# Clustering-gated convolution added to images, then filtered leaky-ReLU up and down resampling

A Trainium2 kernel in raw Bass, and a series of changes to it. Each change is traced through the code, then its result is given.

The kernel runs in stages: a strided grouped convolution into `conv_dram`, k-means on the channels of the first sample, cluster means per sample, an EM mixture that yields gates, and `resample`. In `resample` there are 2,048 units of two images each, in 1,024 groups of two units, and each engine walks the same slots through `schedule`, with a hardware loop over the middle units. The sync engine loads `img` and `low`, GpSimd adds the bias, the tensor engine does the interpolation and the filter matmuls into PSUM banks, and the scalar and vector engines evacuate them. Filter products, except those of `d1`, use a high and a low float32r part. Counting semaphores such as `x_summed`, `b1_out`, `b2_mm`, `u2_mm` and `leaky_out` order every reuse of a bank or buffer, with waits computed by `cnt`.

## The inputs

The reference program's inputs, by name, type and shape:

~~~text
x: float32 [8, 512, 128, 128]
L0_conv_w_down: float32 [256, 2, 3, 3]
L0_conv_w_conv: float32 [8, 2]
L0_conv_w_up: float32 [512]
L1_conv_bias: float32 [512]
L1_conv_up_filter: float32 [12]
L1_conv_down_filter: float32 [12]
~~~

## The kernel

This version passes the check below. Parts that the changes do not touch are left out, as marked.

~~~python
from contextlib import ExitStack
import numpy as np
import concourse.bass as bass
from concourse import mybir
ALU = mybir.AluOpType
ACT = mybir.ActivationFunctionType
AX = mybir.AxisListType
F32 = mybir.dt.float32
F32R = mybir.dt.float32r
P = 128
B, CH, H, W = 8, 512, 128, 128
C = CH // 2
CB = C // P
HO, WO = H // 2, W // 2
PX = HO * WO
TAPS = 2 * 3 * 3
K, N = 8, 2
KM_ITERS, EM_ITERS = 10, 10
EPS = 1e-6
FT = 12
UH, UW = 2 * H, 2 * W
SLOPE, GAIN = 0.2, 2.0 ** 0.5
QR = 16
NQ = HO // QR
IN_ROWS = 2 * QR + 1
V_ROWS = 10
T_ROWS = QR - V_ROWS
GR = P // B
G_PX = PX // GR
UNITS = B * CH // 2
GROUPS = UNITS // 2
# ... lines 32 to 65 left out
def build(nc, x, w_down, w_conv, w_up, bias, up_filter, down_filter, consts, out):
    at = constants()[1]
    ctx = ExitStack()
    with ctx:
        def sb(name, shape, dt=F32):
            return ctx.enter_context(nc.sbuf_tensor(name, shape, dt))
        def sem(name):
            return ctx.enter_context(nc.semaphore(name))
        conv_dram = nc.dram_tensor("conv_dram", (B * C, PX), F32, kind="Internal").ap()
        mean_dram = nc.dram_tensor("mean_dram", (B, K, PX), F32, kind="Internal").ap()
        bank = [ctx.enter_context(nc.psum_tensor(f"bank{i}", [P, 512], F32)) for i in range(8)]
# ... lines 77 to 91 left out
        def const(name):
            a, b = at[name]
            return cst[:, a:b]
# ... lines 95 to 99 left out
        def convolution():
            with ExitStack() as own:
                def sb(name, shape, dt=F32):
                    return own.enter_context(nc.sbuf_tensor(name, shape, dt))
                def sem(name):
                    return own.enter_context(nc.semaphore(name))
# ... lines 106 to 117 left out
                UB = CB * NQ
# ... lines 119 to 124 left out
                def _(sp):
                    sp.dma_start(cst[:], consts[:, 0:n_small]).then_inc(small_loaded, 16)
                    with nc.allow_non_contiguous_dma(reason="a few small weights"):
                        sp.dma_start(tap_w[:], w_down.rearrange("(b c) i h w -> c b (i h w)", b=CB)).then_inc(small_loaded, 16)
                    sp.dma_start(up_f[:], up_filter.rearrange("(o t) -> o t", o=1).to_broadcast([P, FT])).then_inc(small_loaded, 16)
                    sp.dma_start(down_f[:], down_filter.rearrange("(o t) -> o t", o=1).to_broadcast([P, FT])).then_inc(small_loaded, 16)
                    sp.dma_start(w_up_all[:], w_up.rearrange("(o t) -> o t", o=1).to_broadcast([P, CH])).then_inc(small_loaded, 16)
                    sp.dma_start(wc_all[:].rearrange("p k n -> p (k n)"), w_conv.rearrange("k n -> (k n)").rearrange("(o t) -> o t", o=1).to_broadcast([P, K * N])).then_inc(small_loaded, 16)
                    for b in range(B):
                        sp.dma_start(bias_all[:, b * CH:(b + 1) * CH], bias.rearrange("(o t) -> o t", o=1).to_broadcast([P, CH])).then_inc(small_loaded, 16)
                    sp.dma_start(taps[:], consts[:, n_small:n_small + 2 * FT * UH]).then_inc(taps_loaded, 16)
                    def load(b, n, wait):
                        cb, q = n // NQ, n % NQ
                        if wait is not None:
                            sp.wait_ge(v_done, wait)
                            sp.wait_ge(t_done, wait)
                        lo = 1 if q == 0 else 0
                        src = x[bass.ds(b, 1)] if not isinstance(b, int) else x[b:b + 1]
                        src = src.rearrange("o (b c i) h w -> (o b) c i h w", b=CB, i=2)[cb]
                        sp.dma_start(rows_in[n % 2][:, :, lo:, :],
                                     src[:, :, 2 * QR * q - 1 + lo:2 * QR * (q + 1), :]).then_inc(in_loaded[n % 2], 16)
                    for n in range(UB):
                        load(0, n, n - 1 if n >= 2 else None)
                    with sp.Fori(1, B) as b:
                        for n in range(UB):
                            load(b, n, UB * b + n - 1)
                @block.vector
                def _(v):
                    v.memset(ones[:], 1.0).then_inc(ready, 1)
                    v.wait_ge(small_loaded, 16 * (6 + B))
                    v.tensor_tensor(diag[:], ident[:, None, :].to_broadcast([P, CB * TAPS, P]),
                                    tap_w[:].rearrange("p b t -> p (b t)")[:, :, None].to_broadcast([P, CB * TAPS, P]),
                                    ALU.mult).then_inc(diag_ready, 1)
                    v.wait_ge(taps_loaded, 16)
                    v.tensor_scalar(up_f[:], up_f[:], 2.0, None, ALU.mult).then_inc(ready, 1)
                    v.wait_ge(ready, 2)
                    n = 2
                    for t in range(FT):
                        for mat, f, k in ((up_t[:], up_f, 0), (down_t[:].rearrange("p j o -> p (j o)"), down_f, 1)):
                            where = taps[:, (k * FT + t) * UH:(k * FT + t + 1) * UH]
                            if t == 0:
                                v.tensor_scalar(mat, where, f[:, t:t + 1], None, ALU.mult).then_inc(ready, 1)
                            else:
                                v.wait_ge(ready, n - 1)
                                v.scalar_tensor_tensor(out=mat, in0=where, scalar=f[:, t:t + 1], in1=mat,
                                                       op0=ALU.mult, op1=ALU.add).then_inc(ready, 1)
                            n += 1
                    v.wait_ge(ready, n)
                    for full, high in ((up_t, up_h), (down_t, down_h)):
                        v.tensor_copy(high[:], full[:]).then_inc(ready, 1)
                    v.wait_ge(ready, n + 2)
                    for full, high, rest in ((up_t, up_h, up_l), (down_t, down_h, down_l)):
                        v.tensor_tensor(rest[:], full[:], high[:].bitcast(F32), ALU.subtract).then_inc(ready, 1)
                    def unit(b, n, first):
                        cb, q = n // NQ, n % NQ
                        v.wait_ge(in_loaded[n % 2], 16 * (n // 2 + 1) if first else (16 * (UB // 2)) * b + 16 * (n // 2 + 1))
                        if not (first and n < 2):
                            v.wait_ge(conv_stored[n % 2], 16 * (n // 2) if first else (16 * (UB // 2)) * b + 16 * (n // 2))
                        for s, (i, kh, kw) in enumerate(order):
                            r0 = 1 if (q == 0 and kh == 0) else 0
                            dst = conv[n % 2][:, r0:V_ROWS, (1 if kw == 0 else 0):]
                            w = tap_w[:, cb, (i * 3 + kh) * 3 + kw:(i * 3 + kh) * 3 + kw + 1]
                            src = conv_in(n, i, kh, kw, r0, V_ROWS)
                            last = s == TAPS - 1
                            if s == 0:
                                ins = v.tensor_scalar(dst, src, w, None, ALU.mult)
                            else:
                                v.wait_ge(vec_step, (TAPS - 1) * n + s if first else (TAPS - 1) * UB * b + ((TAPS - 1) * n + s))
                                ins = v.scalar_tensor_tensor(out=dst, in0=src, scalar=w, in1=dst, op0=ALU.mult, op1=ALU.add)
                            ins.then_inc(v_done if last else vec_step, 1)
                    for n in range(UB):
                        unit(0, n, True)
                    with v.Fori(1, B) as b:
                        for n in range(UB):
                            unit(b, n, False)
                @block.tensor
                def _(pe):
                    pe.wait_ge(diag_ready, 1)
                    def unit(b, n, first):
                        cb = n // NQ
                        pe.wait_ge(in_loaded[n % 2], 16 * (n // 2 + 1) if first else (16 * (UB // 2)) * b + 16 * (n // 2 + 1))
                        if not (first and n < 2):
                            pe.wait_ge(t_copied, n - 1 if first else UB * b + (n - 1))
                        acc = bank[n % 2][:, 0:T_ROWS * WO].rearrange("p (r w) -> p r w", r=T_ROWS)
                        for s, (i, kh, kw) in enumerate(order):
                            mm = pe.matmul(acc[:, :, (1 if kw == 0 else 0):],
                                           diag[:, cb * TAPS + (i * 3 + kh) * 3 + kw, :],
                                           conv_in(n, i, kh, kw, V_ROWS, QR), start=(s == 0), stop=(s == TAPS - 1),
                                           skip_group_check=True)
                        mm.then_inc(t_done, 1)
                    for n in range(UB):
                        unit(0, n, True)
                    with pe.Fori(1, B) as b:
                        for n in range(UB):
                            unit(b, n, False)
                @block.scalar
                def _(act):
                    def unit(b, n, first):
                        cb, q = n // NQ, n % NQ
                        act.wait_ge(t_done, n + 1 if first else UB * b + (n + 1))
                        if not (first and n < 2):
                            act.wait_ge(conv_stored[n % 2], 16 * (n // 2) if first else (16 * (UB // 2)) * b + 16 * (n // 2))
                        nc.scalar.activation(conv[n % 2][:, V_ROWS:, :].rearrange("p r w -> p (r w)"),
                                             bank[n % 2][:, 0:T_ROWS * WO], ACT.Copy).then_inc(t_copied, 1)
                        act.wait_ge(t_copied, n + 1 if first else UB * b + (n + 1))
                        act.wait_ge(v_done, n + 1 if first else UB * b + (n + 1))
                        rows = conv_dram[cb * P:(cb + 1) * P] if first else conv_dram[bass.ds(C * b + cb * P, P)]
                        act.dma_start(rows[:, q * QR * WO:(q + 1) * QR * WO],
                                      conv[n % 2][:].rearrange("p r w -> p (r w)")).then_inc(conv_stored[n % 2], 16)
                    for n in range(UB):
                        unit(0, n, True)
                    with act.Fori(1, B) as b:
                        for n in range(UB):
                            unit(b, n, False)
                    for i in range(2):
                        act.wait_ge(conv_stored[i], 16 * B * UB // 2)
        def clusters(soh, sohn):
            with ExitStack() as own:
                def sb(name, shape, dt=F32):
                    return own.enter_context(nc.sbuf_tensor(name, shape, dt))
                def sem(name):
                    return own.enter_context(nc.semaphore(name))
                NB = PX // P
# ... lines 248 to 298 left out
                ITERS = KM_ITERS + 1
                STEPS = 11
                block = own.enter_context(nc.Block())
                @block.sync
                def _(sp):
                    for cb in range(CB):
                        sp.dma_start(xx[:, cb, :], conv_dram[cb * P:(cb + 1) * P]).then_inc(xx_loaded, 16)
                @block.vector
                def _(v):
                    n = 0
                    def chain(ins):
                        nonlocal n
                        n += 1
                        ins.then_inc(step, 1)
                        v.wait_ge(step, n)
                    v.wait_ge(xx_loaded, 16 * CB)
# ... lines 315 to 321 left out
                    for cb in range(CB):
                        v.tensor_scalar(xs[:, cb, :], xx[:, cb, :], mn[:, cb:cb + 1], rng[:, cb:cb + 1],
                                        ALU.subtract, ALU.mult).then_inc(xs_ready, 1)
                    v.tensor_copy(wgt[:].rearrange("p b k -> p (b k)"), const("first_points")).then_inc(w_ready, 1)
                    for i in range(CB):
                        v.wait_ge(gram_mm, i + 1)
# ... lines 328 to 335 left out
                    with v.Fori(0, ITERS) as r:
                        m = 0
                        def chain_r(ins):
                            nonlocal m
                            m += 1
                            ins.then_inc(step, 1)
                            v.wait_ge(step, r * STEPS + (base + m))
                        v.wait_ge(xc_ready, r + 1)
# ... lines 344 to 397 left out
                def _(pe):
                    for t in range(NB * CB // 4):
                        cb, b0 = t % CB, 4 * (t // CB)
                        pe.wait_ge(xs_ready, cb + 1)
                        if t >= 4:
                            pe.wait_ge(tr_copied, t - 3)
                        for j in range(4):
                            mm = pe.transpose(bank[4 + t % 4][:, j * P:(j + 1) * P], xs[:, cb, (b0 + j) * P:(b0 + j + 1) * P], ident)
                        mm.then_inc(tr_ready, 1)
                    pe.wait_ge(tr_copied, NB * CB // 4)
                    for i in range(CB):
                        for t in range(NB):
                            mm = pe.matmul(bank[i][:, 0:C], xs_t[:, t, i * P:(i + 1) * P], xs_t[:, t, :],
                                           start=(t == 0), stop=(t == NB - 1))
                        mm.then_inc(gram_mm, 1)
                    pe.wait_ge(ready, 1)
                    with pe.Fori(0, ITERS) as r:
                        pe.wait_ge(w_ready, r + 2)
                        for i in range(CB):
                            for j in range(CB):
                                mm = pe.matmul(bank[2][:, i * K:(i + 1) * K], gram[:, j, i * P:(i + 1) * P], wgt[:, j, :],
                                               start=(j == 0), stop=(j == CB - 1))
                        mm.then_inc(xc_ready, 1)
                        pe.wait_ge(wx_ready, r + 1)
                        for j in range(CB):
                            mm = pe.matmul(bank[3][:, 0:K], ones[:], wx[:, j, :], start=(j == 0), stop=(j == CB - 1))
                        mm.then_inc(c2_ready, 1)
                        pe.wait_ge(oh_ready, r + 1)
                        for j in range(CB):
                            mm = pe.matmul(bank[4][:, 0:K], ones[:], oh[:, j, :], start=(j == 0), stop=(j == CB - 1))
                        mm.then_inc(cnt_ready, 1)
                    pe.wait_ge(w_ready, ITERS + 2)
                    for t in range(8):
                        if t >= 2:
                            pe.wait_ge(cl_copied, t - 1)
                        for j in range(CB):
                            mm = pe.matmul(bank[t % 2][0:K, :], ohn[:, j, :], xx[:, j, t * 512:(t + 1) * 512],
                                           start=(j == 0), stop=(j == CB - 1))
                        mm.then_inc(cl_mm, 1)
                    pe.wait_ge(sd_ready, 1)
                    pe.matmul(bank[5][:, 0:K], ones[0:K, :], spread_d[:], start=True, stop=True).then_inc(sp_bcast, 1)
                    pe.wait_ge(soh_ready, 1)
                    for j in range(CB):
                        mm = pe.matmul(bank[6][:, 0:K], ones[:], soh[:, j, :], start=(j == 0), stop=(j == CB - 1))
                    mm.then_inc(scnt_ready, 1)
                @block.scalar
                def _(act):
                    for t in range(NB * CB // 4):
                        cb, b0 = t % CB, 4 * (t // CB)
                        act.wait_ge(tr_ready, t + 1)
                        nc.scalar.activation(xs_t[:, b0:b0 + 4, cb * P:(cb + 1) * P],
                                             bank[4 + t % 4][:].rearrange("p (t c) -> p t c", t=4), ACT.Copy).then_inc(tr_copied, 1)
                    for t in range(8):
                        act.wait_ge(cl_mm, t + 1)
                        nc.scalar.activation(cl[:, t * 512:(t + 1) * 512], bank[t % 2][0:K, :], ACT.Copy).then_inc(cl_copied, 1)
                    act.wait_ge(cl_mean, 1)
                    nc.scalar.activation(xs[0:K, 0, :], cl[:], ACT.Square, bias=cl_neg[:, 0:1],
                                         accum_out=spread[:, 0:1]).then_inc(cl_spread, 1)
        def cluster_means(sohn):
            with ExitStack() as own:
                def sb(name, shape, dt=F32):
                    return own.enter_context(nc.sbuf_tensor(name, shape, dt))
                def sem(name):
                    return own.enter_context(nc.semaphore(name))
# ... lines 462 to 467 left out
                T = PX // 512
                block = own.enter_context(nc.Block())
                @block.sync
                def _(sp):
                    for b in range(B):
                        if b >= 2:
                            sp.wait_ge(cm_mm, T * (b - 1))
                        sp.dma_start(xb[b % 2][:], conv_dram[b * C:(b + 1) * C].rearrange("(j c) p -> c j p", j=CB)).then_inc(xb_loaded[b % 2], 16)
                @block.tensor
                def _(pe):
                    for b in range(B):
                        pe.wait_ge(xb_loaded[b % 2], 16 * (b // 2 + 1))
                        for t in range(T):
                            u = b * T + t
                            if u >= 4:
                                pe.wait_ge(cm_copied, u - 3)
                            for j in range(CB):
                                mm = pe.matmul(bank[u % 4][0:K, :], sohn[:, j, :], xb[b % 2][:, j, t * 512:(t + 1) * 512],
                                               start=(j == 0), stop=(j == CB - 1))
                            mm.then_inc(cm_mm, 1)
                @block.scalar
                def _(act):
                    for b in range(B):
                        if b >= 2:
                            act.wait_ge(cm_stored[b % 2], 16 * (b // 2))
                        for t in range(T):
                            u = b * T + t
                            act.wait_ge(cm_mm, u + 1)
                            nc.scalar.activation(cm[b % 2][:, t * 512:(t + 1) * 512], bank[u % 4][0:K, :], ACT.Copy).then_inc(cm_copied, 1)
                        act.wait_ge(cm_copied, T * (b + 1))
                        act.dma_start(mean_dram[b], cm[b % 2][:]).then_inc(cm_stored[b % 2], 16)
                    for i in range(2):
                        act.wait_ge(cm_stored[i], 16 * B // 2)
        def mixture(soh):
            with ExitStack() as own:
                def sb(name, shape, dt=F32):
                    return own.enter_context(nc.sbuf_tensor(name, shape, dt))
                def sem(name):
                    return own.enter_context(nc.semaphore(name))
                NK = N * K
# ... lines 508 to 555 left out
                @block.sync
                def _(sp):
                    for b in range(B):
                        sp.dma_start(data[b * GR:(b + 1) * GR], mean_dram[b].rearrange("k (g p) -> g k p", g=GR)).then_inc(data_loaded, 16)
                @block.vector
                def _(v):
                    n = 0
                    def chain(ins, wait=True):
                        nonlocal n
                        n += 1
                        ins.then_inc(step, 1)
                        if wait:
                            v.wait_ge(step, n)
# ... lines 569 to 584 left out
                    PER = 1 + (NK - N) + 3 + N + 4 + 8
                    with v.Fori(0, EM_ITERS) as r:
                        m = 0
                        def chain_r(ins, wait=True):
                            nonlocal m
                            m += 1
                            ins.then_inc(step, 1)
                            if wait:
                                v.wait_ge(step, r * PER + (base + m))
                        chain_r(v.reciprocal(ivar[:], var[:]))
                        for k in range(K):
                            for i in range(N):
# ... lines 597 to 601 left out
                                else:
                                    v.wait_ge(sq_used if k == 1 else step, r * N + (i + 1) if k == 1 else r * PER + (base + 1 + (k - 2) * N + i + 1))
                                    chain_r(v.scalar_tensor_tensor(out=maha[:, i, :], in0=src, scalar=s, in1=maha[:, i, :],
                                                                   op0=ALU.mult, op1=ALU.add), False)
# ... lines 606 to 663 left out
                def _(pe):
                    pe.wait_ge(data_loaded, 16 * B)
                    pe.matmul(bank[0][:, 0:K], const("first_of_batch"), data[:, :, 0], start=True, stop=True)
                    pe.matmul(bank[0][:, K:NK], const("last_of_batch"), data[:, :, G_PX - 1], start=True, stop=True)
                    pe.wait_ge(moments, 1)
                    pe.matmul(bank[1][:, 0:K], const("same_batch"), sums[:, 0:K], start=True, stop=True).then_inc(moments_mm, 1)
                    pe.wait_ge(moments, 2)
                    pe.matmul(bank[2][:, 0:K], const("same_batch"), sums[:, K:2 * K], start=True, stop=True).then_inc(moments_mm, 1)
                    with pe.Fori(0, EM_ITERS) as r:
                        pe.wait_ge(partial, r * (4 * K + 1) + (4 * K + 1))
                        pe.matmul(bank[3][:, 0:2 * NK + N], const("same_batch"), sums[:], start=True, stop=True).then_inc(total, 1)
                    pe.wait_ge(y_ready, 1)
                    pe.transpose(bank[4][0:K, 0:P], y[:], ident)
                    for j in range(CB):
                        mm = pe.transpose(bank[5][0:K, j * P:(j + 1) * P], soh[:, j, :], ident)
                    mm.then_inc(yt_mm, 1)
                    pe.wait_ge(yb_ready, 1)
                    for b in range(B):
                        if b >= 2:
                            pe.wait_ge(gate_used, b - 1)
                        pe.matmul(bank[b % 2][:, 0:C], y_b[:, b, :], soh_t[:], start=True, stop=True).then_inc(gate_mm, 1)
                @block.scalar
                def _(act):
                    with act.Fori(0, EM_ITERS) as r:
                        act.wait_ge(params, r + 1)
                        nc.scalar.activation(lvar[:], var[:], ACT.Ln).then_inc(logs, 1)
                        nc.scalar.activation(lwts[:], wts[:], ACT.Ln).then_inc(logs, 1)
                        for k in range(K):
                            for i in range(N):
                                nc.scalar.activation(sq[:, i * K + k, :], data[:, k, :], ACT.Square,
                                                     bias=mu_neg[:, i * K + k:i * K + k + 1]).then_inc(squared, 1)
                        act.wait_ge(shifted, r + 1)
                        nc.scalar.activation(resp[:], maha[:], ACT.Exp).then_inc(expd, 1)
                    act.wait_ge(z_ready, 1)
                    nc.scalar.activation(y[:], z[:], ACT.Exp, scale=-1.0).then_inc(e_ready, 1)
        def resample():
            with ExitStack() as own:
                def sb(name, shape, dt=F32):
                    return own.enter_context(nc.sbuf_tensor(name, shape, dt))
                def sem(name):
                    return own.enter_context(nc.semaphore(name))
                img = [sb(f"img{i}", [P, 4, W]) for i in range(2)]
                low = [sb(f"low{i}", [HO, 2, WO]) for i in range(2)]
                low_v = [sb(f"low_v{i}", [P, H]) for i in range(2)]
                x_sum = [sb(f"x_sum{i}", [P, 2, W]) for i in range(2)]
                x_h = [sb(f"x_h{i}", [P, 2, W], F32R) for i in range(2)]
                x_l = [sb(f"x_l{i}", [P, 2, W], F32R) for i in range(2)]
                up1_h = [sb(f"up1_h{i}", [P, 2 * UH], F32R) for i in range(2)]
                up1_l = [sb(f"up1_l{i}", [P, 2 * UH], F32R) for i in range(2)]
                act_t = [sb(f"act_t{i}", [P, 2, UH]) for i in range(2)]
                act_l = [[sb(f"act_l{i}_{j}", [P, 2, UH]) for j in range(2)] for i in range(2)]
                dn1_h = [sb(f"dn1_h{i}", [P, 2, 2 * W], F32R) for i in range(2)]
                dn1_l = [sb(f"dn1_l{i}", [P, 2, 2 * W], F32R) for i in range(2)]
                res = [sb(f"res{i}", [P, 4, W]) for i in range(2)]
                img_loaded = [sem(f"img_loaded{i}") for i in range(2)]
                low_loaded = [sem(f"low_loaded{i}") for i in range(2)]
                res_stored = [sem(f"res_stored{i}") for i in range(2)]
                biased = sem("biased")
                b1_mm = sem("b1_mm")
                b1_out = sem("b1_out")
                b2_mm = sem("b2_mm")
                x_summed = sem("x_summed")
                x_high = sem("x_high")
                x_ready = sem("x_ready")
                u1_mm = sem("u1_mm")
                u1_high = sem("u1_high")
                u1_out = sem("u1_out")
                u2_mm = sem("u2_mm")
                slope_out = sem("slope_out")
                leaky_out = sem("leaky_out")
                d1_mm = sem("d1_mm")
                d1_high = sem("d1_high")
                d1_out = sem("d1_out")
                d2_mm = sem("d2_mm")
                res_ready = sem("res_ready")
                images = x.rearrange("b c h w -> h (b c) w")
                results = out.rearrange("b c h w -> h (b c) w")
                lows = conv_dram.rearrange("c (h w) -> h c w", h=HO)
                FIRST, LAST = -2, UNITS + 2
                LOOP0, LOOP1 = 8, UNITS - 4
                def schedule(eng, slot):
                    for u in range(FIRST, LOOP0):
                        slot(u, 0, u)
                    with eng.Fori(LOOP0 // 4, LOOP1 // 4) as r:
                        for m in range(4):
                            slot(None, r, m)
                    for u in range(LOOP1, LAST + 1):
                        slot(u, 0, u)
                def has(u, lag):
                    return u is None or 0 <= u - lag < UNITS
                def cnt(u, r, m, k, per=1, of=1):
                    if u is not None:
                        return (u + k) // of * per
                    return r * (4 // of * per) + (m + k) // of * per
                block = own.enter_context(nc.Block())
                @block.sync
                def _(sp):
                    def slot(u, r, m):
                        if m % 2 or not has(u, -4):
                            return
                        p = (m // 2) % 2
                        g4 = cnt(u, r, m, 4, per=4, of=2)
                        g2 = cnt(u, r, m, 4, per=2, of=2)
                        used = cnt(u, r, m, 2)
                        if u is None:
                            g4, g2, used = sp.snap(g4), sp.snap(g2), sp.snap(used)
                        if not (u is not None and u < 0):
                            sp.wait_ge(x_summed, used)
                        sp.dma_start(img[p][:], images[:, bass.ds(g4, 4), :] if u is None else images[:, g4:g4 + 4, :]).then_inc(img_loaded[p], 16)
                        sp.dma_start(low[p][:], lows[:, bass.ds(g2, 2), :] if u is None else lows[:, g2:g2 + 2, :]).then_inc(low_loaded[p], 16)
                    slot(-4, 0, -4)
                    schedule(sp, slot)
                @block.gpsimd
                def _(pool):
                    def slot(u, r, m):
                        if m % 2 or not has(u, -2):
                            return
                        p = ((m + 2) // 2) % 2
                        pool.wait_ge(img_loaded[p], cnt(u, r, m, 2 + 4, per=16, of=4))
                        g4 = cnt(u, r, m, 2, per=4, of=2)
                        bg = bias_all[:, bass.ds(g4, 4)] if u is None else bias_all[:, g4:g4 + 4]
                        nc.gpsimd.tensor_tensor(img[p][:], img[p][:], bg[:, :, None].to_broadcast([P, 4, W]), ALU.add).then_inc(biased, 1)
                    schedule(pool, slot)
                @block.tensor
                def _(pe):
                    pe.wait_ge(ready, 2 + 2 * FT + 4)
                    def slot(u, r, m):
                        group = m % 2 == 0 and has(u, -2)
                        p = m % 2
                        if group:
                            q = ((m + 2) // 2) % 2
                            pe.wait_ge(low_loaded[q], cnt(u, r, m, 2 + 4, per=16, of=4))
                            if not (u is not None and u < 0):
                                pe.wait_ge(x_summed, cnt(u, r, m, 2))
                            pe.matmul(bank[0][:, 0:H], low[q][:].rearrange("p c w -> p (c w)"), const("lin")[0:HO],
                                      start=True, stop=True).then_inc(b1_mm, 1)
                        if has(u, 0):
                            pe.wait_ge(x_ready, cnt(u, r, m, 1))
                            if not (u is not None and u < 1):
                                pe.wait_ge(u1_out, cnt(u, r, m, 0))
                            for i in range(2):
                                for k, (a, f) in enumerate(((x_h, up_h), (x_h, up_l), (x_l, up_h))):
                                    mm = pe.matmul(bank[1][:, i * UH:(i + 1) * UH], a[p][:, i, :], f[:], start=(k == 0), stop=(k == 2))
                            mm.then_inc(u1_mm, 1)
                        if has(u, 1):
                            pe.wait_ge(u1_out, cnt(u, r, m, 0))
                            for j in range(2):
                                if not (u is not None and u < 2):
                                    pe.wait_ge(leaky_out, cnt(u, r, m, -1, per=2) + (j - 1))
                                for k, (f, a) in enumerate(((up_h, up1_h), (up_l, up1_h), (up_h, up1_l))):
                                    mm = pe.matmul(bank[2 + j][:], f[:, j * P:(j + 1) * P], a[1 - p][:], start=(k == 0), stop=(k == 2))
                                mm.then_inc(u2_mm, 1)
                        if has(u, 2):
                            pe.wait_ge(leaky_out, cnt(u, r, m, -1, per=2))
                            if not (u is not None and u < 3):
                                pe.wait_ge(d1_out, cnt(u, r, m, -2))
                            for k in range(2):
                                for i in range(2):
                                    for j in range(2):
                                        mm = pe.matmul(bank[4][:, (k * 2 + i) * W:(k * 2 + i + 1) * W],
                                                       act_l[p][j][:, i, k * P:(k + 1) * P], down_t[:, j, :],
                                                       start=(j == 0), stop=(j == 1))
                            mm.then_inc(d1_mm, 1)
                        if has(u, 3):
                            pe.wait_ge(d1_out, cnt(u, r, m, -2))
                            if not (u is not None and u < 4):
                                pe.wait_ge(res_ready, cnt(u, r, m, -3))
                            for k in range(2):
                                for i, (f, a) in enumerate(((down_h, dn1_h), (down_l, dn1_h), (down_h, dn1_l))):
                                    mm = pe.matmul(bank[5][:, 0:2 * W], f[:, k, :], a[1 - p][:, k, :],
                                                   start=(k == 0 and i == 0), stop=(k == 1 and i == 2))
                            mm.then_inc(d2_mm, 1)
                        if group:
                            pe.wait_ge(b1_out, cnt(u, r, m, 4, of=2))
                            pe.matmul(bank[0][:, 0:2 * W], low_v[q][:], const("lin_pair"), start=True, stop=True).then_inc(b2_mm, 1)
                    schedule(pe, slot)
                @block.scalar
                def _(act):
                    def slot(u, r, m):
                        p = m % 2
                        if m % 2 == 0 and has(u, -2):
                            q = ((m + 2) // 2) % 2
                            act.wait_ge(b1_mm, cnt(u, r, m, 4, of=2))
                            nc.scalar.activation(low_v[q][:], bank[0][:, 0:H], ACT.Copy).then_inc(b1_out, 1)
                        if has(u, 0):
                            act.wait_ge(u1_mm, cnt(u, r, m, 1))
                            nc.scalar.activation(up1_h[p][:], bank[1][:], ACT.Copy).then_inc(u1_high, 1)
                        if has(u, 1):
                            for j in range(2):
                                act.wait_ge(u2_mm, cnt(u, r, m, 0, per=2) + (j - 1))
                                if not (u is not None and u < 2):
                                    act.wait_ge(leaky_out, cnt(u, r, m, -1, per=2) + (j - 1))
                                nc.scalar.activation(act_t[j][:].rearrange("p i h -> p (i h)"), bank[2 + j][:], ACT.Copy,
                                                     scale=SLOPE * GAIN).then_inc(slope_out, 1)
                        if has(u, 2):
                            act.wait_ge(d1_mm, cnt(u, r, m, -1))
                            nc.scalar.activation(dn1_h[p][:].rearrange("p k w -> p (k w)"), bank[4][:], ACT.Copy).then_inc(d1_high, 1)
                        if has(u, 3):
                            v = (m - 3) % 4
                            act.wait_ge(d2_mm, cnt(u, r, m, -2))
                            if v % 2 == 0 and not (u is not None and u < 7):
                                act.wait_ge(res_stored[v // 2], cnt(u, r, m, -3, per=16, of=4))
                            nc.scalar.activation(res[v // 2][:, 2 * (v % 2):2 * (v % 2) + 2, :].rearrange("p i w -> p (i w)"),
                                                 bank[5][:, 0:2 * W], ACT.Copy).then_inc(res_ready, 1)
                            if v % 2 == 1:
                                act.wait_ge(res_ready, cnt(u, r, m, -2))
                                g4 = (u - 4) * 2 if u is not None else r * 8 + (m - 4) * 2
                                act.dma_start(results[:, bass.ds(g4, 4), :] if u is None else results[:, g4:g4 + 4, :],
                                              res[v // 2][:]).then_inc(res_stored[v // 2], 16)
                    schedule(act, slot)
                    for i in range(2):
                        act.wait_ge(res_stored[i], 16 * GROUPS // 2)
                @block.vector
                def _(v):
                    def slot(u, r, m):
                        if has(u, -1):
                            n = (m + 1) % 4
                            v.wait_ge(b2_mm, cnt(u, r, m, 3, of=2))
                            v.wait_ge(biased, cnt(u, r, m, 3, of=2))
                            if not (u is not None and u < 1):
                                v.wait_ge(u1_mm, cnt(u, r, m, 0))
                            for i in range(2):
                                c0 = cnt(u, r, m, 1, per=2) + i
                                cf = coef[:, bass.ds(c0, 1)] if u is None else coef[:, c0:c0 + 1]
                                ins = v.scalar_tensor_tensor(out=x_sum[n % 2][:, i, :], in0=bank[0][:, (n % 2) * W:(n % 2 + 1) * W], scalar=cf,
                                                             in1=img[n // 2][:, 2 * (n % 2) + i, :], op0=ALU.mult, op1=ALU.add)
                            ins.then_inc(x_summed, 1)
                        if has(u, 3):
                            v.wait_ge(d1_high, cnt(u, r, m, -2))
                            v.tensor_tensor(dn1_l[1 - m % 2][:].rearrange("p k w -> p (k w)"), bank[4][:],
                                            dn1_h[1 - m % 2][:].rearrange("p k w -> p (k w)").bitcast(F32), ALU.subtract).then_inc(d1_out, 1)
                        if has(u, -1):
                            v.wait_ge(x_summed, cnt(u, r, m, 2))
                            v.tensor_copy(x_h[n % 2][:], x_sum[n % 2][:]).then_inc(x_high, 1)
                        if has(u, 0):
                            v.wait_ge(u1_high, cnt(u, r, m, 1))
                            v.tensor_tensor(up1_l[m % 2][:], bank[1][:], up1_h[m % 2][:].bitcast(F32), ALU.subtract).then_inc(u1_out, 1)
                        if has(u, -1):
                            v.wait_ge(x_high, cnt(u, r, m, 2))
                            v.tensor_tensor(x_l[n % 2][:], x_sum[n % 2][:], x_h[n % 2][:].bitcast(F32), ALU.subtract).then_inc(x_ready, 1)
                        if has(u, 1):
                            for j in range(2):
                                v.wait_ge(slope_out, cnt(u, r, m, 0, per=2) + (j - 1))
                                if not (u is not None and u < 3):
                                    v.wait_ge(d1_mm, cnt(u, r, m, -2))
                                v.scalar_tensor_tensor(out=act_l[1 - m % 2][j][:].rearrange("p i h -> p (i h)"), in0=bank[2 + j][:],
                                                       scalar=GAIN, in1=act_t[j][:].rearrange("p i h -> p (i h)"),
                                                       op0=ALU.mult, op1=ALU.max).then_inc(leaky_out, 1)
                    schedule(v, slot)
        soh = sb("soh", [P, CB, K])
# ... lines 914 to 919 left out
_NAMES = ["x", "L0_conv_w_down", "L0_conv_w_conv", "L0_conv_w_up", "L1_conv_bias", "L1_conv_up_filter", "L1_conv_down_filter"]
def kernel(**inputs):
# ... lines 922 to 925 left out
    for name in _NAMES:
        a = np.ascontiguousarray(inputs[name])
        arrays[f"in_{name}"] = a
        args.append(nc.dram_tensor(f"in_{name}", a.shape, mybir.dt.from_np(a.dtype), kind="ExternalInput").ap())
    a = constants()[0]
    arrays["in_consts"] = a
    args.append(nc.dram_tensor("in_consts", a.shape, F32, kind="ExternalInput").ap())
    out = nc.dram_tensor("out_0", (B, CH, H, W), F32, kind="ExternalOutput").ap()
# ... lines 934 to 937 left out
~~~

## The check

Each version is built for the chip and then run in the instruction-level simulator with its race detector on. The run must end, and the outputs must be finite and agree with the reference within bounds. A version can fail by a data race (a PSUM bank conflict among them), a semaphore race, a deadlock, NaN or inf, wrong values, a read of memory that it has not written, or a refusal by the build. The simulator fills memory that was never written with NaN and refuses most reads of bytes that still belong to an earlier tile.

## Change 1, to the kernel above

~~~diff
--- before.py
+++ after.py
@@ -835,7 +835,8 @@
                             mm.then_inc(d2_mm, 1)
                         if group:
                             pe.wait_ge(b1_out, cnt(u, r, m, 4, of=2))
-                            pe.matmul(bank[0][:, 0:2 * W], low_v[q][:], const("lin_pair"), start=True, stop=True).then_inc(b2_mm, 1)
+                            pe.matmul(bank[0][:, 0:W], low_v[q][0:HO, :], const("lin_pair")[0:HO, 0:W], start=True, stop=True)
+                            pe.matmul(bank[6][:, 0:W], low_v[q][HO:P, :], const("lin_pair")[HO:P, W:2 * W], start=True, stop=True).then_inc(b2_mm, 1)
                     schedule(pe, slot)
                 @block.scalar
                 def _(act):
@@ -885,7 +886,7 @@
                             for i in range(2):
                                 c0 = cnt(u, r, m, 1, per=2) + i
                                 cf = coef[:, bass.ds(c0, 1)] if u is None else coef[:, c0:c0 + 1]
-                                ins = v.scalar_tensor_tensor(out=x_sum[n % 2][:, i, :], in0=bank[0][:, (n % 2) * W:(n % 2 + 1) * W], scalar=cf,
+                                ins = v.scalar_tensor_tensor(out=x_sum[n % 2][:, i, :], in0=bank[6 * (n % 2)][:, 0:W], scalar=cf,
                                                              in1=img[n // 2][:, 2 * (n % 2) + i, :], op0=ALU.mult, op1=ALU.add)
                             ins.then_inc(x_summed, 1)
                         if has(u, 3):
~~~

The change replaces the one matmul of `low_v[q]` with `const("lin_pair")` by two half-contraction matmuls into `bank[0]` and `bank[6]`, and the vector engine reads its unit from one of those banks. Two things are to be checked: whether the two row and column slices of `lin_pair` carry every nonzero term, and whether `b2_mm` and `x_summed` order both banks' writes against their reads.

The first matmul takes `low[q][:].rearrange("p c w -> p (c w)")` as stationary operand, so partition `c * 64 + w` of `low_v[q]` holds column w of conv channel c. Channel 0 fills rows 0:64 and channel 1 rows 64:128. The convolution forms channel j from images 2j and 2j+1, the images of unit j. The even unit therefore needs rows `0:HO` with columns `0:W`, the odd one `HO:P` with `W:2 * W`. The other two blocks would join a unit to its neighbour's channel, so no term is lost.

In even slot u the tensor engine handles group g = (u+2)/2. Before that group's first matmul it waits for `x_summed` to reach u+2 = 2g (group 0 has no earlier unit and no such wait), so every earlier read of `bank[0]` and `bank[6]` is over, and `b1_out` ends the scalar read of `bank[0]`. Only the second matmul increments `b2_mm`, but the Trainium skill's TensorE page states that matmuls complete in program order, so the increment covers both. Unit n waits for `b2_mm` at (n+2)//2, its own group's count. The two row tiles write different banks, each with its own `start`.

Verdict: it passes the check.

Result: the version passed the check.

## Change 2, to the kernel above

~~~diff
--- before.py
+++ after.py
@@ -807,12 +807,17 @@
                             mm.then_inc(u1_mm, 1)
                         if has(u, 1):
                             pe.wait_ge(u1_out, cnt(u, r, m, 0))
-                            for j in range(2):
-                                if not (u is not None and u < 2):
-                                    pe.wait_ge(leaky_out, cnt(u, r, m, -1, per=2) + (j - 1))
+                            if not (u is not None and u < 2):
+                                pe.wait_ge(leaky_out, cnt(u, r, m, -1, per=2))
+                            for other in range(2):
                                 for k, (f, a) in enumerate(((up_h, up1_h), (up_l, up1_h), (up_h, up1_l))):
-                                    mm = pe.matmul(bank[2 + j][:], f[:, j * P:(j + 1) * P], a[1 - p][:], start=(k == 0), stop=(k == 2))
-                                mm.then_inc(u2_mm, 1)
+                                    for t in range(2):
+                                        j = 1 - t if other else t
+                                        rows = slice(t * HO, (t + 1) * HO)
+                                        mm = pe.matmul(bank[2 + j][:], f[rows, j * P:(j + 1) * P], a[1 - p][rows, :],
+                                                       start=(other == 0 and k == 0), stop=(other == 1 and k == 2))
+                                        if other == 1 and k == 2:
+                                            mm.then_inc(u2_mm, 1)
                         if has(u, 2):
                             pe.wait_ge(leaky_out, cnt(u, r, m, -1, per=2))
                             if not (u is not None and u < 3):
~~~

The change splits each `u2` matmul into two 64-row halves, interleaves the halves between `bank[2]` and `bank[3]`, and makes one `leaky_out` wait serve both banks. Two things are to be checked: whether each bank accumulates all six products behind a single `start`, and whether each `u2_mm` increment follows the last matmul into the bank that the scalar engine reads after it.

Each unit issues twelve matmuls. With `other` = 0, `t` = 0 writes `bank[2]` from rows 0:64 and `t` = 1 writes `bank[3]` from rows 64:128; with `other` = 1 the banks swap. Each bank gets six products and one `start`, at `k == 0`. The flags are right, but the order is not safe. The sixth matmul (`other` = 0, `k` = 2, `t` = 1) writes `bank[3]` from rows 64:128, and the seventh (`other` = 1, `k` = 0, `t` = 0) writes `bank[3]` from rows 0:64, with no wait between them. The Trainium skill's PSUM page says that different row tiles cannot access one bank at the same time and that software must synchronise them. The two writes collide in `bank[3]`.

The eleventh matmul ends `bank[3]` and gives the first `u2_mm` increment; the twelfth ends `bank[2]`. In slot u the scalar engine waits for 2u-1, that first increment, and then reads `bank[2]`, which is unfinished. This second fault is met later, since the seventh matmul precedes the eleventh.

Verdict: it fails with a data race.

Result: the version failed with a data race.

~~~text
PsumBankConflict: PSUM bank conflict (core 0): PE WRITE(bank3) and the earlier PE WRITE(bank3) both use PSUM bank 3, partitions 0-31, and nothing orders them: the earlier instruction is PE instruction #1562 and engine PE is only synchronized with PE instructions through #1549. PSUM collision: two Tensor Engine matmuls from different row tiles (stationary operands at SBUF partitions 64 and 0, tiling mode 64x128) write the same PSUM bank quadrant (partitions 0-127 and 0-127) without ordering. The PE array runs different row tiles of one tiling mode concurrently; on trn2 this is NRT error 1004 (PSUM_COLLISION) at 4 or more fp32 columns per matmul and silently wrong sums at 1-2 columns. Order the two with a semaphore wait, or put them on different banks. (neuron-cc's scheduler fences such pairs, in a pass concourse does not run; Tile serializes the accesses to each PSUM bank.)
[cut]
~~~

## Change 3, to the kernel above

~~~diff
--- before.py
+++ after.py
@@ -703,7 +703,7 @@
                 def sem(name):
                     return own.enter_context(nc.semaphore(name))
                 img = [sb(f"img{i}", [P, 4, W]) for i in range(2)]
-                low = [sb(f"low{i}", [HO, 2, WO]) for i in range(2)]
+                low = [sb(f"low{i}", [P, 2, WO]) for i in range(2)]
                 low_v = [sb(f"low_v{i}", [P, H]) for i in range(2)]
                 x_sum = [sb(f"x_sum{i}", [P, 2, W]) for i in range(2)]
                 x_h = [sb(f"x_h{i}", [P, 2, W], F32R) for i in range(2)]
@@ -719,6 +719,7 @@
                 low_loaded = [sem(f"low_loaded{i}") for i in range(2)]
                 res_stored = [sem(f"res_stored{i}") for i in range(2)]
                 biased = sem("biased")
+                padded = sem("padded")
                 b1_mm = sem("b1_mm")
                 b1_out = sem("b1_out")
                 b2_mm = sem("b2_mm")
@@ -770,11 +771,13 @@
                         if not (u is not None and u < 0):
                             sp.wait_ge(x_summed, used)
                         sp.dma_start(img[p][:], images[:, bass.ds(g4, 4), :] if u is None else images[:, g4:g4 + 4, :]).then_inc(img_loaded[p], 16)
-                        sp.dma_start(low[p][:], lows[:, bass.ds(g2, 2), :] if u is None else lows[:, g2:g2 + 2, :]).then_inc(low_loaded[p], 16)
+                        sp.dma_start(low[p][0:HO], lows[:, bass.ds(g2, 2), :] if u is None else lows[:, g2:g2 + 2, :]).then_inc(low_loaded[p], 16)
                     slot(-4, 0, -4)
                     schedule(sp, slot)
                 @block.gpsimd
                 def _(pool):
+                    for i in range(2):
+                        nc.gpsimd.memset(low[i][HO:P], 0.0).then_inc(padded, 1)
                     def slot(u, r, m):
                         if m % 2 or not has(u, -2):
                             return
@@ -787,6 +790,7 @@
                 @block.tensor
                 def _(pe):
                     pe.wait_ge(ready, 2 + 2 * FT + 4)
+                    pe.wait_ge(padded, 2)
                     def slot(u, r, m):
                         group = m % 2 == 0 and has(u, -2)
                         p = m % 2
@@ -795,7 +799,7 @@
                             pe.wait_ge(low_loaded[q], cnt(u, r, m, 2 + 4, per=16, of=4))
                             if not (u is not None and u < 0):
                                 pe.wait_ge(x_summed, cnt(u, r, m, 2))
-                            pe.matmul(bank[0][:, 0:H], low[q][:].rearrange("p c w -> p (c w)"), const("lin")[0:HO],
+                            pe.matmul(bank[0][:, 0:H], low[q][:].rearrange("p c w -> p (c w)"), const("lin"),
                                       start=True, stop=True).then_inc(b1_mm, 1)
                         if has(u, 0):
                             pe.wait_ge(x_ready, cnt(u, r, m, 1))
~~~

The change widens `low` to 128 partitions, has GpSimd zero the upper rows once, and lets the first matmul of a group contract over all 128 rows of `low[q]` and `const("lin")`. Two things are to be checked: whether rows `HO:P` of `const("lin")` hold written, finite values, and whether the wait on `padded` orders both memsets before the first read of `low`.

`const` slices only columns of `cst`, and `sp.dma_start(cst[:], consts[:, 0:n_small])` fills all its rows, so rows `HO:P` of `const("lin")` are loaded table data. Each memset increments `padded` on completion and no other line does, so `pe.wait_ge(padded, 2)` puts both before the first read of `low`. Both places hold, given finite entries in that table, whose builder `constants()` is left out.

The Pool queue itself decides. Each memset covers 64 partitions, 64 to 127, which is four shares of sixteen; counted from the instruction's first partition, core 0 clears 64 to 79. The next Pool instruction is the slot -2 add on `img[0]` over 128 partitions, where core 4 writes 64 to 79. The Trainium skill's GPSIMD page says that each core starts the next instruction once its own share is done and that nothing but an instruction's own implementation synchronises the cores. Core 4 has no share in the memset. The add waits only for `img_loaded[0]` at 16, a DMA count that says nothing about the memset of `low[1]`. The tiles differ, yet two cores write the same sixteen partitions unordered.

Verdict: it fails with a data race.

Result: the version failed with a data race.

~~~text
RaceCondition: Serialization hazard (Pool instruction with Q7 core 0 writing SBUF partitions 64-79 then Pool instruction with Q7 core 4 writing SBUF partitions 64-79): the earlier instruction is Pool instruction #6 and engine Pool is only synchronized with Pool instructions through #4 when the current instruction issues; two Q7 cores both reading, or both writing, the same 16 SBUF partitions at the same time can corrupt data and hang the Pool engine (seen on trn2 hardware). Make the Pool engine wait for the earlier instruction's completion before it issues the current one.
Earlier instruction:
I-2882 :  PL Memset out=[dt.float32@low1_set+8192:[[128, 64], [1, 128]]] mode=Const constant=0  update:S[padded]++1
Current instruction:
[cut]
~~~

## Change 4, to the kernel above

~~~diff
--- before.py
+++ after.py
@@ -703,7 +703,7 @@
                 def sem(name):
                     return own.enter_context(nc.semaphore(name))
                 img = [sb(f"img{i}", [P, 4, W]) for i in range(2)]
-                low = [sb(f"low{i}", [HO, 2, WO]) for i in range(2)]
+                low = [sb(f"low{i}", [P, 2, WO]) for i in range(2)]
                 low_v = [sb(f"low_v{i}", [P, H]) for i in range(2)]
                 x_sum = [sb(f"x_sum{i}", [P, 2, W]) for i in range(2)]
                 x_h = [sb(f"x_h{i}", [P, 2, W], F32R) for i in range(2)]
@@ -719,6 +719,7 @@
                 low_loaded = [sem(f"low_loaded{i}") for i in range(2)]
                 res_stored = [sem(f"res_stored{i}") for i in range(2)]
                 biased = sem("biased")
+                padded = sem("padded")
                 b1_mm = sem("b1_mm")
                 b1_out = sem("b1_out")
                 b2_mm = sem("b2_mm")
@@ -770,7 +771,7 @@
                         if not (u is not None and u < 0):
                             sp.wait_ge(x_summed, used)
                         sp.dma_start(img[p][:], images[:, bass.ds(g4, 4), :] if u is None else images[:, g4:g4 + 4, :]).then_inc(img_loaded[p], 16)
-                        sp.dma_start(low[p][:], lows[:, bass.ds(g2, 2), :] if u is None else lows[:, g2:g2 + 2, :]).then_inc(low_loaded[p], 16)
+                        sp.dma_start(low[p][0:HO], lows[:, bass.ds(g2, 2), :] if u is None else lows[:, g2:g2 + 2, :]).then_inc(low_loaded[p], 16)
                     slot(-4, 0, -4)
                     schedule(sp, slot)
                 @block.gpsimd
@@ -787,6 +788,7 @@
                 @block.tensor
                 def _(pe):
                     pe.wait_ge(ready, 2 + 2 * FT + 4)
+                    pe.wait_ge(padded, 2)
                     def slot(u, r, m):
                         group = m % 2 == 0 and has(u, -2)
                         p = m % 2
@@ -795,7 +797,7 @@
                             pe.wait_ge(low_loaded[q], cnt(u, r, m, 2 + 4, per=16, of=4))
                             if not (u is not None and u < 0):
                                 pe.wait_ge(x_summed, cnt(u, r, m, 2))
-                            pe.matmul(bank[0][:, 0:H], low[q][:].rearrange("p c w -> p (c w)"), const("lin")[0:HO],
+                            pe.matmul(bank[0][:, 0:H], low[q][:].rearrange("p c w -> p (c w)"), const("lin"),
                                       start=True, stop=True).then_inc(b1_mm, 1)
                         if has(u, 0):
                             pe.wait_ge(x_ready, cnt(u, r, m, 1))
@@ -875,6 +877,8 @@
                         act.wait_ge(res_stored[i], 16 * GROUPS // 2)
                 @block.vector
                 def _(v):
+                    for i in range(2):
+                        v.memset(low[i][HO:P], 0.0).then_inc(padded, 1)
                     def slot(u, r, m):
                         if has(u, -1):
                             n = (m + 1) % 4
~~~

The change widens `low` to 128 partitions, has the vector engine zero the upper rows once, and lets the first matmul of a group contract over all 128 rows of `low[q]` and `const("lin")`. Two things are to be checked: whether the wait on `padded` orders both memsets before any matmul reads `low`, and whether rows `HO:P` of `const("lin")` hold written, finite values.

The two memsets that `v.memset(low[i][HO:P], 0.0).then_inc(padded, 1)` issues open the vector block and wait on nothing. They give the only increments of `padded`, so the value 2 means that both have completed. The tensor engine passes `pe.wait_ge(padded, 2)` before `schedule(pe, slot)`, so the first matmul of every group follows both memsets. The only other writer of `low` is the load into `low[p][0:HO]`, partitions 0 to 63, while the memsets cover 64 to 127. The ranges are disjoint, so the zeros stay for all 1,024 groups, and `low_loaded[q]` still guards the loaded rows.

`const` returns `cst[:, a:b]`, which keeps every partition, and `sp.dma_start(cst[:], consts[:, 0:n_small])` fills all of them. The vector engine waits for `small_loaded` at 16 * 14 before its later `ready` increments, and the tensor engine waits for `ready` at 30. Rows `HO:P` of `const("lin")` are thus table data rather than unwritten NaN. Given finite entries in this table (the body of `constants()` is left out), each meets a zero of `low`, so the 64 added products contribute 0 and `bank[0]` receives the same sums.

Verdict: it passes the check.

Result: the version passed the check.

## Change 5, on top of change 4

~~~diff
--- before.py
+++ after.py
@@ -776,6 +776,8 @@
                     schedule(sp, slot)
                 @block.gpsimd
                 def _(pool):
+                    for i in range(2):
+                        nc.gpsimd.memset(low[i][HO:P], 0.0).then_inc(padded, 1)
                     def slot(u, r, m):
                         if m % 2 or not has(u, -2):
                             return
~~~

The change adds on GpSimd the two memsets of `low[i][HO:P]` that the vector engine also issues, each incrementing `padded`. Two things are to be checked: whether the two engines' writes to the same rows of `low` are ordered against each other, and whether the tensor engine's wait for `padded` to reach 2 covers every memset of the rows it reads.

On GpSimd the first instruction in the block is the memset of `low[0][HO:P]`, and on the vector engine it is a memset of the same 64 rows. Neither queue holds a wait before its memset: `pool.wait_ge(img_loaded[p], ...)` and `v.wait_ge(b2_mm, ...)` stand inside the slots, after the memsets. The engines have separate instruction streams, and neither waits for `padded`. Two writes of the same bytes of `low[0]` are therefore unordered, which is a data race. Both store 0.0, so the values agree; the check still refuses it.

`padded` now receives four increments, two per engine, and `pe.wait_ge(padded, 2)` passes after any two. One memset of `low[0]` from each engine already makes 2, with neither memset of `low[1]` finished, so the wait no longer covers the rows that the matmuls read. This second fault lies behind the wait on the tensor engine, whereas the memsets open both queues, so the write against write on `low[0]` is met first.

Verdict: it fails with a data race.

Result: the version failed with a data race.

~~~text
RaceCondition: Single-core race (core 0)
WRITE(low0) without proper synchronization with prior op WRITE(low0) which is Pool instruction #5, but this WRITE is only synchronized with Pool instructions through #4.
Prior Instruction I-2881 :  PL Memset out=[dt.float32@low0_set+8192:[[128, 64], [1, 128]]] mode=Const constant=0  update:S[padded]++1
Current Instruction I-3872 : DVE Memset out=[dt.float32@low0_set+8192:[[128, 64], [1, 128]]] mode=Const constant=0  update:S[padded]++1
~~~
